# FFN feature reads split into half-blocks and issued up to two pairs ahead, with one landing semaphore per buffer and half

A Trainium2 kernel in raw Bass, reviewed for correctness before it was run.

## The reference

~~~python
import numpy as np
import jax
import jax.numpy as jnp
def _softmax(x, axis=-1):
    return jax.nn.softmax(x, axis=axis)
def _gelu(x):
    return jax.nn.gelu(x, approximate=True)
def _silu(x):
    return jax.nn.silu(x)
def _sigmoid(x):
    return jax.nn.sigmoid(x)
def _layernorm(x, axis=-1, eps=1e-05):
    m = jnp.mean(x, axis=axis, keepdims=True)
    v = jnp.var(x, axis=axis, keepdims=True)
    return (x - m) / jnp.sqrt(v + eps)
def _scatter_add(tgt, idx, src, axis=0):
    return tgt.at[idx].add(src)
def _segment_sum(src, seg, n):
    return jax.ops.segment_sum(src, seg, n)
kernel_name = 'mk_hybrid_d1_jaxref_r8_db9910'
def setup_inputs(seed: int=0):
    np.random.seed(seed)
    _w = jnp.asarray
    def _L0_attn_a_setup():
        import jax, jax.numpy as jnp
        import numpy as np
        D_MODEL = 256
        NUM_HEADS = 16
        DK = D_MODEL // NUM_HEADS
        key = jax.random.key(seed)
        kx, kq, kk, kv, ko = jax.random.split(key, 5)
        s = 1.0 / np.sqrt(D_MODEL)
        return {'x': jax.random.normal(kx, (4, 256, D_MODEL), dtype=jnp.float32), 'Wq': jax.random.normal(kq, (D_MODEL, D_MODEL), dtype=jnp.float32) * s, 'Wk': jax.random.normal(kk, (D_MODEL, D_MODEL), dtype=jnp.float32) * s, 'Wv': jax.random.normal(kv, (D_MODEL, D_MODEL), dtype=jnp.float32) * s, 'Wo': jax.random.normal(ko, (D_MODEL, D_MODEL), dtype=jnp.float32) * s}
    _L0_attn_a_in = _L0_attn_a_setup()
    def _L0_attn_b_setup():
        import jax, jax.numpy as jnp
        import numpy as np
        B, L, H, NH = (2, 256, 256, 16)
        K = H // NH
        EPS = 1e-05
        SCALE = K ** (-0.5)
        def _gla(q, k, v, g):
            def step(S, xs):
                q_t, k_t, v_t, g_t = xs
                S = jnp.exp(g_t)[:, :, None] * S + k_t[:, :, None] * v_t[:, None, :]
                o_t = jnp.einsum('bk,bkv->bv', q_t, S)
                return (S, o_t)
            S0 = jnp.zeros((q.shape[0], q.shape[2], v.shape[2]), dtype=q.dtype)
            xs = (jnp.swapaxes(q, 0, 1), jnp.swapaxes(k, 0, 1), jnp.swapaxes(v, 0, 1), jnp.swapaxes(g, 0, 1))
            _, o = jax.lax.scan(step, S0, xs)
            return jnp.swapaxes(o, 0, 1)
        key = jax.random.key(seed)
        k0, k1, k2, k3, k4 = jax.random.split(key, 5)
        std = 0.02
        return {'hidden_states': jax.random.normal(k0, (B, L, H), dtype=jnp.float32), 'Wq': jax.random.normal(k1, (K, H), dtype=jnp.float32) * std, 'Wk': jax.random.normal(k2, (K, H), dtype=jnp.float32) * std, 'Wog': jax.random.normal(k3, (H, H), dtype=jnp.float32) * std, 'Wig': jax.random.normal(k4, (H, H), dtype=jnp.float32) * std, 'g_weight': jnp.ones((H,), dtype=jnp.float32)}
    _L0_attn_b_in = _L0_attn_b_setup()
    def _L0_ffn_setup():
        import jax, jax.numpy as jnp
        import numpy as np
        HIDDEN = 256
        INTER = 1024
        COMPRESSION = 128.9
        def _n_ctrl(out_size, in_size):
            return max(16, int(out_size * in_size / COMPRESSION))
        def _catmull_rom_grid(n_ctrl, n_samples):
            t = np.linspace(0.0, n_ctrl - 1.0, n_samples, dtype=np.float64)
            i = np.clip(np.floor(t).astype(np.int64), 0, n_ctrl - 2)
            f = (t - i).astype(np.float32)
            idx = np.stack([np.clip(i + k, 0, n_ctrl - 1) for k in (-1, 0, 1, 2)], axis=0)
            return (jnp.asarray(idx.astype(np.int32)), jnp.asarray(f))
        def spline_reconstruct(control_points, out_size, in_size):
            n = out_size * in_size
            idx, f = _catmull_rom_grid(control_points.shape[0], n)
            p0, p1, p2, p3 = (control_points[idx[0]], control_points[idx[1]], control_points[idx[2]], control_points[idx[3]])
            f2 = f * f
            f3 = f2 * f
            w = 0.5 * (2.0 * p1 + (p2 - p0) * f + (2.0 * p0 - 5.0 * p1 + 4.0 * p2 - p3) * f2 + (3.0 * p1 - p0 - 3.0 * p2 + p3) * f3)
            return w.reshape(out_size, in_size)
        key = jax.random.key(seed)
        k0, k1, k2, k3 = jax.random.split(key, 4)
        hidden_states = jax.random.normal(k0, (4, 256, HIDDEN), dtype=jnp.float32)
        gate_cp = jax.random.normal(k1, (_n_ctrl(INTER, HIDDEN),), dtype=jnp.float32) * 0.02
        up_cp = jax.random.normal(k2, (_n_ctrl(INTER, HIDDEN),), dtype=jnp.float32) * 0.02
        down_cp = jax.random.normal(k3, (_n_ctrl(HIDDEN, INTER),), dtype=jnp.float32) * 0.02
        return {'hidden_states': hidden_states, 'gate_cp': gate_cp, 'up_cp': up_cp, 'down_cp': down_cp}
    _L0_ffn_in = _L0_ffn_setup()
    _d = {'L0_attn_a_x': _L0_attn_a_in['x'], 'L0_attn_a_Wq': _L0_attn_a_in['Wq'], 'L0_attn_a_Wk': _L0_attn_a_in['Wk'], 'L0_attn_a_Wv': _L0_attn_a_in['Wv'], 'L0_attn_a_Wo': _L0_attn_a_in['Wo'], 'L0_attn_b_Wq': _L0_attn_b_in['Wq'], 'L0_attn_b_Wk': _L0_attn_b_in['Wk'], 'L0_attn_b_Wog': _L0_attn_b_in['Wog'], 'L0_attn_b_Wig': _L0_attn_b_in['Wig'], 'L0_attn_b_g_weight': _L0_attn_b_in['g_weight'], 'L0_ffn_gate_cp': _L0_ffn_in['gate_cp'], 'L0_ffn_up_cp': _L0_ffn_in['up_cp'], 'L0_ffn_down_cp': _L0_ffn_in['down_cp']}
    _x0 = _d['L0_attn_a_x']
    _d['L0_attn_a_x'] = jax.random.normal(jax.random.fold_in(jax.random.key(seed), 1), (16, 256, 256), dtype=_x0.dtype)
    del _x0
    return _d
def reference(L0_attn_a_x, L0_attn_a_Wq, L0_attn_a_Wk, L0_attn_a_Wv, L0_attn_a_Wo, L0_attn_b_Wq, L0_attn_b_Wk, L0_attn_b_Wog, L0_attn_b_Wig, L0_attn_b_g_weight, L0_ffn_gate_cp, L0_ffn_up_cp, L0_ffn_down_cp):
    def _L0_attn_a_ref(x, Wq, Wk, Wv, Wo):
        import jax, jax.numpy as jnp
        import numpy as np
        D_MODEL = 256
        NUM_HEADS = 16
        DK = D_MODEL // NUM_HEADS
        B, S, D = x.shape
        H, dk = (NUM_HEADS, DK)
        q = (x @ Wq.T).reshape(B, S, H, dk).transpose(0, 2, 1, 3)
        k = (x @ Wk.T).reshape(B, S, H, dk).transpose(0, 2, 1, 3)
        v = (x @ Wv.T).reshape(B, S, H, dk).transpose(0, 2, 1, 3)
        scores = jnp.einsum('bhqd,bhkd->bhqk', q, k) / jnp.sqrt(jnp.float32(dk))
        causal = jnp.tril(jnp.ones((S, S), dtype=bool))
        scores = jnp.where(causal, scores, jnp.finfo(scores.dtype).min)
        probs = jax.nn.softmax(scores, axis=-1)
        attn = jnp.einsum('bhqk,bhkd->bhqd', probs, v)
        attn = attn.transpose(0, 2, 1, 3).reshape(B, S, D)
        return attn @ Wo.T
    def _L0_attn_b_ref(hidden_states, Wq, Wk, Wog, Wig, g_weight):
        import jax, jax.numpy as jnp
        import numpy as np
        B, L, H, NH = (2, 256, 256, 16)
        K = H // NH
        EPS = 1e-05
        SCALE = K ** (-0.5)
        def _gla(q, k, v, g):
            def step(S, xs):
                q_t, k_t, v_t, g_t = xs
                S = jnp.exp(g_t)[:, :, None] * S + k_t[:, :, None] * v_t[:, None, :]
                o_t = jnp.einsum('bk,bkv->bv', q_t, S)
                return (S, o_t)
            S0 = jnp.zeros((q.shape[0], q.shape[2], v.shape[2]), dtype=q.dtype)
            xs = (jnp.swapaxes(q, 0, 1), jnp.swapaxes(k, 0, 1), jnp.swapaxes(v, 0, 1), jnp.swapaxes(g, 0, 1))
            _, o = jax.lax.scan(step, S0, xs)
            return jnp.swapaxes(o, 0, 1)
        x = hidden_states
        q = x @ Wq.T
        k_sig = jax.nn.sigmoid(x @ Wk.T)
        q = jax.nn.silu(q) * SCALE
        gf = jax.nn.log_sigmoid(-k_sig)
        o = _gla(q, k_sig, x, gf)
        go = o @ Wog.T + x @ Wig.T
        rms = o * jax.lax.rsqrt(jnp.mean(o * o, axis=-1, keepdims=True) + EPS) * g_weight
        return rms * go * jax.nn.sigmoid(go)
    def _L0_ffn_ref(hidden_states, gate_cp, up_cp, down_cp):
        import jax, jax.numpy as jnp
        import numpy as np
        HIDDEN = 256
        INTER = 1024
        COMPRESSION = 128.9
        def _n_ctrl(out_size, in_size):
            return max(16, int(out_size * in_size / COMPRESSION))
        def _catmull_rom_grid(n_ctrl, n_samples):
            t = np.linspace(0.0, n_ctrl - 1.0, n_samples, dtype=np.float64)
            i = np.clip(np.floor(t).astype(np.int64), 0, n_ctrl - 2)
            f = (t - i).astype(np.float32)
            idx = np.stack([np.clip(i + k, 0, n_ctrl - 1) for k in (-1, 0, 1, 2)], axis=0)
            return (jnp.asarray(idx.astype(np.int32)), jnp.asarray(f))
        def spline_reconstruct(control_points, out_size, in_size):
            n = out_size * in_size
            idx, f = _catmull_rom_grid(control_points.shape[0], n)
            p0, p1, p2, p3 = (control_points[idx[0]], control_points[idx[1]], control_points[idx[2]], control_points[idx[3]])
            f2 = f * f
            f3 = f2 * f
            w = 0.5 * (2.0 * p1 + (p2 - p0) * f + (2.0 * p0 - 5.0 * p1 + 4.0 * p2 - p3) * f2 + (3.0 * p1 - p0 - 3.0 * p2 + p3) * f3)
            return w.reshape(out_size, in_size)
        gate_w = spline_reconstruct(gate_cp, INTER, HIDDEN)
        up_w = spline_reconstruct(up_cp, INTER, HIDDEN)
        down_w = spline_reconstruct(down_cp, HIDDEN, INTER)
        gate = jnp.einsum('bsh,ih->bsi', hidden_states, gate_w)
        up = jnp.einsum('bsh,ih->bsi', hidden_states, up_w)
        inter = jax.nn.silu(gate) * up
        return jnp.einsum('bsi,hi->bsh', inter, down_w)
    x = L0_attn_a_x
    x = x + _L0_attn_a_ref(_layernorm(x, axis=-1), L0_attn_a_Wq, L0_attn_a_Wk, L0_attn_a_Wv, L0_attn_a_Wo)
    x = x + _L0_ffn_ref(_layernorm(x, axis=-1), L0_ffn_gate_cp, L0_ffn_up_cp, L0_ffn_down_cp)
    x = x + _L0_attn_b_ref(_layernorm(x, axis=-1), L0_attn_b_Wq, L0_attn_b_Wk, L0_attn_b_Wog, L0_attn_b_Wig, L0_attn_b_g_weight)
    x = x + _L0_ffn_ref(_layernorm(x, axis=-1), L0_ffn_gate_cp, L0_ffn_up_cp, L0_ffn_down_cp)
    return x
_drawn_inputs = setup_inputs
def setup_inputs(seed=0):
    import zlib
    import numpy as np
    out = dict(_drawn_inputs(seed))
    spreads = {'L0_attn_b_g_weight': (1.0, 0.2)}
    factors = {'L0_attn_b_Wog': 2.934}
    for name, (base, spread) in spreads.items():
        noise = np.random.default_rng([zlib.crc32(name.encode()), seed]).standard_normal(out[name].shape)
        drawn = base * np.exp(spread * noise) if base else spread * noise
        out[name] = jnp.asarray(drawn.astype(out[name].dtype))
    for name, factor in factors.items():
        out[name] = (out[name] * factor).astype(out[name].dtype)
    return out
~~~

## The kernel before

This version passed the check below.

Parts that the change does not touch are left out, as marked.

~~~python
from contextlib import ExitStack
import numpy as np
import concourse.bass as bass
from concourse import mybir
ACT = mybir.ActivationFunctionType
ALU = mybir.AluOpType
AX = mybir.AxisListType
F32 = mybir.dt.float32
F32R = mybir.dt.float32r
BF16 = mybir.dt.bfloat16
P = 128
B = 16
S = 256
D = 256
NT = B * S // P
TB = S // P
CT = D // P
H = 16
DK = D // H
HH = 8
NP = H // 2
EPS = 1e-5
NEG = -3.0e38
INTER = 1024
MT = INTER // P
N_CTRL = 2033
WIN = 6
FRONT = 2
BACK = 3
N_CP = FRONT + N_CTRL + BACK
NF = 42
NFX = 3 * NF
NB = 14
FSTEP = P + 1
FROWS = 3 * FSTEP
KG = 16
GROUPS = (0, 16, 32, 64, 96)
CROSS = 48
NEAR = (64, 96)
GR = 112
AM = 3 * P
GROW = 2.0 ** 60
BIG = 3.0e38
LEAD = 2
LAG = 4
BEHIND = 3
WDN = D + 4
HALF = 64
K_S = 3 * DK
K_ST = K_S + 2
PR = HH // 2
# ... lines 52 to 55 left out
def spline_features():
# ... lines 57 to 65 left out
    ]
    rows = np.arange(n) // D
    base = 127 * (rows // 64) + 2 * (rows % 64) - FRONT
    phi = np.zeros((n, WIN))
    for k in range(4):
# ... lines 71 to 113 left out
def build(nc, x, a_wq, a_wk, a_wv, a_wo, b_wq, b_wk, b_wog, b_wig, g_weight, cpw_in, psi_in, feat_in, mom_in,
          starts, out):
    outer = ExitStack()
    with outer:
        def sb(name, shape, dt, where=outer):
            return where.enter_context(nc.sbuf_tensor(name, shape, dt))
        sems = {}
        def sem(name):
            sems[name] = outer.enter_context(nc.semaphore(name))
            return sems[name]
        bank = [outer.enter_context(nc.psum_tensor(f"bank{n}", [P, 512], F32)) for n in range(4)]
        pair_a = outer.enter_context(nc.psum_tensor("pair_a", [P, 2, 512], F32))
        pair_b = outer.enter_context(nc.psum_tensor("pair_b", [P, 2, 512], F32))
# ... lines 127 to 129 left out
        X = sb("X", [P, NT, D], F32)
# ... lines 131 to 144 left out
        quarter = sb("quarter", [P, 1], F32)
        cst = sb("cst", [NFX, 2, MT, P], F32R)
        wd_hi = sb("wd_hi", [P, MT, D], F32R)
        wd_lo = sb("wd_lo", [P, MT, D], F32R)
# ... lines 149 to 167 left out
        with ExitStack() as at:
# ... lines 169 to 180 left out
            V = sb("V", [P, 2, TB, H, 32], F32, at)
# ... lines 182 to 190 left out
        with ExitStack() as ft:
            stk = sb("stk", [P, 2, MT, 2 * S], F32R, ft)
            xr = sb("xr", [P, 2 * TB, D], F32, ft)
            fs = sb("fs", [P, 2, 3, 2 * S], F32R, ft)
# ... lines 195 to 220 left out
        wdx = nc.dram_tensor("wdx", [INTER + 1, D], F32, kind="Internal").ap()
        fx = nc.dram_tensor("fx", [2, 3 * FROWS + P, 2 * S], F32, kind="Internal").ap()
# ... lines 223 to 243 left out
        a_bn, a_mv, a_ve = counted("a_bn", 2), counted("a_mv", 2), counted("a_ve", 1)
        a_xn = counted("a_xn", 2)
        a_xl = counted("a_xl", 1)
        a_qkl = counted("a_qkl", 2)
        a_mx = counted("a_mx", NP)
        a_m = counted("a_m", 4)
        a_mh, a_ml = counted("a_mh", 2), counted("a_ml", 2)
        a_rd, a_at = counted("a_rd", 2), counted("a_at", 2)
        a_atl = counted("a_atl", 1)
        a_res = counted("a_res", 1)
        by_dve = [a_bn, a_mv, a_ve, a_xn, a_xl, a_qkl, a_mx, a_m, a_mh, a_ml, a_rd, a_at, a_atl, a_res]
        a_rs, a_pm = counted("a_rs", 1), counted("a_pm", NP)
        by_pool = [a_rs, a_pm]
        a_xh, a_qkh = counted("a_xh", 1), counted("a_qkh", 2)
        a_v, a_e = counted("a_v", 1), counted("a_e", NP)
        a_o, a_ath = counted("a_o", 2), counted("a_ath", 1)
        by_act = [a_xh, a_qkh, a_v, a_e, a_o, a_ath]
        a_xT, a_qkp, a_vp = counted("a_xT", 1), counted("a_qkp", 2), counted("a_vp", 1)
        a_sp, a_mT, a_stp = counted("a_sp", NP), counted("a_mT", 2), counted("a_stp", NP)
        a_pv, a_ot, a_atT, a_y = counted("a_pv", NP), counted("a_ot", 2), counted("a_atT", 1), counted("a_y", 1)
        by_pe = [a_xT, a_qkp, a_vp, a_sp, a_mT, a_stp, a_pv, a_ot, a_atT, a_y]
        N_STACK = 6
        a_stk = [counted(f"a_stk{h}", 16 * N_STACK) for h in range(2)]
        a_md = [counted(f"a_md{h}", 64) for h in range(2)]
        passed_dve, passed_pool = sem("passed_dve"), sem("passed_pool")
        passed_act, passed_sp = sem("passed_act"), sem("passed_sp")
        s_out = sem("out_stored")
        def ffn_semaphores():
            f = Signals()
            def own(n, count):
                return counted(f"f_{n}", count)
            f.bn, f.mv, f.nm, f.ve = own("bn", 4), own("mv", 4), own("nm", 1), own("ve", 1)
            f.xl, f.ml = own("xl", CT), own("ml", 1)
            f.up, f.il, f.res = own("up", MT), own("il", MT), own("res", 2)
            f.dve = [f.bn, f.mv, f.nm, f.ve, f.xl, f.ml, f.up, f.il, f.res]
            f.rs, f.mr = own("rs", 1), own("mr", 1)
            f.pool = [f.rs, f.mr]
            f.xn, f.xh, f.mh = own("xn", 4), own("xh", CT), own("mh", 1)
            f.si, f.ih = own("si", MT), own("ih", MT)
            f.act = [f.xn, f.xh, f.mh, f.si, f.ih]
            f.xT, f.mp = own("xT", CT), own("mp", 1)
            f.gp, f.upp, f.dp = own("gp", MT), own("upp", MT), own("dp", MT + 1)
            f.pe = [f.xT, f.mp, f.gp, f.upp, f.dp]
            f.xw, f.mw, f.ld = own("xw", 64), own("mw", 32), own("ld", 16 * MT)
            f.sp = [f.xw, f.mw, f.ld]
            return f
        f_ = ffn_semaphores()
        def gla_semaphores():
            f = Signals()
            def own(n, count=1):
                return counted(f"g_{n}", count)
            f.bn, f.mv, f.nm, f.ve, f.xl = own("bn", 2), own("mv", 2), own("nm"), own("ve"), own("xl")
            f.sf, f.rc, f.sb, f.qd, f.kd = own("sf"), own("rc", 2), own("sb"), own("qd"), own("kd")
            f.am, f.vs = own("am"), own("vs")
            f.dve = [f.bn, f.mv, f.nm, f.ve, f.xl, f.sf, f.rc, f.sb, f.qd, f.kd, f.am, f.vs]
            f.rs, f.mr = own("rs"), own("mr")
            f.rr, f.mu, f.res = own("rr"), own("mu", 2), own("res")
            f.pool = [f.rs, f.mr, f.rr, f.mu, f.res]
            f.xn, f.xh, f.gh, f.qs, f.kt, f.ks = own("xn", 2), own("xh"), own("gh"), own("qs"), own("kt"), own("ks")
            f.dt, f.de = own("dt"), own("de")
            f.wh, f.sq, f.rm, f.gs = own("wh"), own("sq", 2), own("rm", 2), own("gs")
            f.act = [f.xn, f.xh, f.gh, f.qs, f.kt, f.ks, f.dt, f.de, f.wh, f.sq, f.rm, f.gs]
            f.xT, f.qk, f.xw, f.ap, f.gi, f.o = own("xT"), own("qk"), own("xw"), own("ap"), own("gi"), own("o", 2)
            f.pe = [f.xT, f.qk, f.xw, f.ap, f.gi, f.o]
            return f
        g_ = gla_semaphores()
        def lead(eng, owned):
            for s in owned:
                eng.sem_inc(s, LEAD * per[s.name])
        def upto(s, b, k):
            return per[s.name] * (b + LEAD) + k
        def mm3(pe, dst, l_hi, l_lo, r_hi, r_lo, first, last):
            pe.matmul(dst, l_hi, r_hi, start=first, stop=False)
            pe.matmul(dst, l_hi, r_lo, start=False, stop=False)
            return pe.matmul(dst, l_lo, r_hi, start=False, stop=last)
        x_t = x.rearrange("b (t p) c -> p (b t) c", p=P)
        out_t = out.rearrange("b (t p) c -> p (b t) c", p=P)
        bank_y4 = bank_y[:, :].rearrange("p (t h w) -> p t h w", t=TB, h=HH)
        def run_periods(eng, period):
            period(0, 0, 0, prev=False)
            for b in range(1, B - 3):
                period(b, b // 2, b % 2)
            period(B - 3, B // 2 - 2, 1, nxt3=False)
            period(B - 2, B // 2 - 1, 0, nxt2=False, nxt3=False)
            period(B - 1, B // 2 - 1, 1, nxt=False, nxt2=False, nxt3=False)
        PAIRS = B // 2
        READY = (4, 7, 10)
        def group(n, after):
# ... lines 332 to 357 left out
        def stack_rows(eng, u, h, r):
            for a in range(2):
                src = slice(HALF * a, HALF * a + HALF)
                rows = slice(HALF * a + DK * r, HALF * a + DK * r + DK)
                slots = slice(2 * r, 2 * r + 2) if r < 2 else slice(0, 4, 3)
                to, of = stack[rows, u, h].bitcast(F32), stage[src, h, slots, :].bitcast(F32)
                if r < 2:
                    to, of = to.rearrange("p i k s -> p i (k s)"), of.rearrange("p k s -> p (k s)")
# ... lines 366 to 374 left out
        def _(sp):
# ... lines 376 to 382 left out
            def stack_half(b, u, h):
                sp.wait_ge(a_qkh, upto(a_qkh, b, h + 1))
                sp.sem_inc(passed_sp, 1)
                sp.wait_ge(a_qkl, upto(a_qkl, b, h + 1))
                sp.sem_inc(passed_sp, 1)
                sp.wait_ge(a_stp, upto(a_stp, b - 2, 4 * h + 4))
                for r in range(3):
# ... lines 390 to 413 left out
                sp.wait_ge(s_wdn, 5)
                sp.dma_start(wdx[0:INTER].rearrange("(n p) d -> p n d", p=P),
                             wdn[:, :, :, 0:D].rearrange("p q h d -> p (q h) d")).then_inc(s_wdx, 16)
                sp.dma_start(wdx[INTER:INTER + 1], wdn[0:1, 0, 0, 0:D]).then_inc(s_wdx, 16)
            def load_down(groups):
                sp.wait_ge(s_wdx, 32)
                for k in groups:
                    sp.dma_start(wd_lo[8 * k:8 * k + 8, :, :].bitcast(F32),
                                 wdx[64 * k + 1:64 * k + 65].rearrange("(m j) d -> j m d", j=8)).then_inc(s_wd, 16)
            def period(b, j, u, prev=True, nxt=True, nxt2=True, nxt3=True):
                if b < B - 4:
                    ahead = bass.ds(TB * (b + 4), TB)
                    sp.dma_start(X[:, ahead, :], x_t[:, ahead, :]).then_inc(s_x[3], 16)
                max_rows(b, u, 1)
                if nxt2:
                    stack_half(b + 2, u, 0)
                if nxt and not nxt2:
                    load_down(range(KG // 2))
                if nxt:
                    max_rows(b + 1, 1 - u, 0)
                if nxt2:
                    stack_half(b + 2, u, 1)
                if b in (1, 2):
                    sp.wait_ge(s_zero, 1)
                    sp.dma_start(copies[b - 1, :, D, :].rearrange("v (p k) -> v p k", k=32),
                                 zeros[48 * (b - 1):48 * b, :]).then_inc(s_zeros, 16)
                if b == 3:
                    sp.wait_ge(s_c, 24)
                    sp.dma_start(feat.rearrange("p r c -> p (r c)"), feat_in).then_inc(s_feat, 16)
                if b == 8:
                    store_down()
                if nxt and not nxt2:
                    f1_write_x(0, 0)
                    f1_write_moments(0, 0)
                    load_down(range(KG // 2, KG))
            copies = fx[:, 0:3 * FROWS, :].rearrange("u (v q) t -> u v q t", q=FROWS)
            def ffn(base, store, first):
                def write(u, slot, at, n, landed):
                    sp.dma_start(copies[u, 0:2, at:at + n, :].rearrange("v p t -> p v t"),
                                 fs[0:n, :, slot, :].bitcast(F32)).then_inc(landed, 16)
                    sp.dma_start(copies[u, 2, at:at + n, :], fs[0:n, 0, slot, :].bitcast(F32)).then_inc(landed, 16)
                def write_x(g, u):
                    sp.wait_ge(f_.xl, upto(f_.xl, base + g, CT))
                    sp.wait_ge(f_.ld, upto(f_.ld, base + g - 2, 16 * MT))
                    for c in range(CT):
                        write(u, c, P * c, P, f_.xw)
                def write_moments(g, u):
                    sp.wait_ge(f_.ml, upto(f_.ml, base + g, 1))
                    write(u, CT, 2 + 2 * FSTEP, P - 2, f_.mw)
                def read(g, u):
                    sp.wait_ge(f_.xw, upto(f_.xw, base + g, 64))
                    sp.wait_ge(f_.mw, upto(f_.mw, base + g, 32))
                    sp.wait_ge(f_.upp, upto(f_.upp, base + g - 1, 1))
                    for m in range(MT):
                        at = 2 + KG * m
                        rows = fx[u, at:at + 9 * FSTEP, :].rearrange("(r q) t -> r q t", q=FSTEP)[:, 0:NB, :]
                        sp.dma_start(stk[0:NFX, u, m, :].bitcast(F32), rows).then_inc(f_.ld, 16)
                def period(g, u, prev=True, nxt=True, nxt2=True, nxt3=True):
                    if nxt2 and prev:
                        write_x(g + 2, u)
                    if nxt:
                        read(g + 1, 1 - u)
                    if prev:
                        store(g - 1)
                    else:
                        first()
                    if nxt2:
                        write_moments(g + 2, u)
                return write_x, write_moments, read, run_pairs(period)
            def store(g):
                sp.wait_ge(f_.res, upto(f_.res, g + PAIRS, 2))
                sp.dma_start(out_t[:, bass.ds(2 * TB * g, 2 * TB), :],
                             X[:, bass.ds(2 * TB * g, 2 * TB), :]).then_inc(s_out, 16)
            def load_gla_constants():
                sp.wait_ge(a_res, upto(a_res, B - 1, 1))
                sp.dma_start(gw_row[:, :], g_weight.rearrange("(o c) -> o c", o=1).to_broadcast([P, D])
                             ).then_inc(s_gload, 16)
                sp.dma_start(win[:, :, :], starts).then_inc(s_gload, 16)
            f1_write_x, f1_write_moments, f1_read, run_f1 = ffn(0, lambda g: None, load_gla_constants)
            f2_write_x, f2_write_moments, f2_read, run_f2 = ffn(PAIRS, store, lambda: None)
            run_periods(sp, period)
            f1_write_x(1, 1)
            sp.wait_ge(s_zeros, 32)
            sp.wait_ge(a_stp, upto(a_stp, B - 2, NP))
            f1_read(0, 0)
            f1_write_moments(1, 1)
            f1_write_x(2, 0)
            sp.wait_ge(a_stp, upto(a_stp, B - 1, NP))
            run_f1(sp)
            f2_write_x(0, 0)
            f2_write_moments(0, 0)
            f2_read(0, 0)
            f2_write_x(1, 1)
            f2_write_moments(1, 1)
            f2_write_x(2, 0)
            run_f2(sp)
            for h in range(2):
                sp.wait_ge(f_.res, upto(f_.res, 2 * PAIRS - 1, h + 1))
                tok = slice(TB * (B - 2 + h), TB * (B - 1 + h))
                sp.dma_start(out_t[:, tok, :], X[:, tok, :]).then_inc(s_out, 16)
            sp.wait_ge(s_out, 16 * (PAIRS + 1))
        @block.gpsimd
        def _(pool):
            pool.memset(ident[:, :], 0.0).then_inc(s_ident, 1)
            pool.wait_ge(s_ident, 1)
            pool.affine_select(out=ident[:, :], in_=ident[:, :], compare_op=ALU.not_equal, fill=1.0, base=0,
                               pattern=[[-1, P]], channel_multiplier=1).then_inc(s_ident, 1)
            pool.wait_ge(s_ident, 2)
            pool.tensor_copy(ident16[:, :], ident[:, :]).then_inc(s_ident, 1)
            pool.memset(half_neg[:, :], -0.5).then_inc(s_const, 1)
            lead(pool, by_pool + f_.pool + g_.pool)
            def ones_rows(u, a):
                rows = slice(HALF * a + 2 * DK, HALF * a + HALF)
                pool.memset(stack[rows, u, :, :, 1].bitcast(F32), 1.0).then_inc(s_stack, 1)
                pool.wait_ge(s_stack, 2 * u + a)
            def rstd(b, u):
                pool.wait_ge(a_ve, upto(a_ve, b, 1))
                pool.tensor_tensor(rs[:, u, :], ve[:, u, :], half_neg[:, 0:TB], ALU.pow).then_inc(a_rs, 1)
            def mask(b, p):
                pool.wait_ge(a_e, upto(a_e, b, p + 1))
                pool.sem_inc(passed_pool, 1)
                diag = prob[:, p % 4, :, 0:2 * P].rearrange("p h (t q) -> p h t q", t=2)
                pool.affine_select(out=diag, in_=diag, compare_op=ALU.is_ge, fill=0.0, base=0,
                                   pattern=[[0, 2], [0, 2], [1, P]], channel_multiplier=-1).then_inc(a_pm, 1)
            def factor_piece(n):
                w, k = divmod(n, 8)
                if n == 0:
                    pool.wait_ge(s_cp, 32)
                    pool.wait_ge(s_prep_ps, 7)
                else:
                    pool.wait_ge(s_c, n)
                if k < 4:
                    m = slice(2 * k, 2 * k + 2)
                    pool.tensor_tensor(prod[:, m], psi[:, m], cpw[:, w, m].rearrange("p m (o k) -> p m o k", o=1)
                                       .to_broadcast([P, 2, NF, WIN]), ALU.mult).then_inc(s_c, 1)
                elif k < 6:
                    m = slice(4 * (k - 4), 4 * (k - 4) + 4)
                    pool.tensor_tensor(prod[:, m, :, 0:3], prod[:, m, :, 0:3], prod[:, m, :, 3:6],
# ... lines 552 to 620 left out
            def g_residual(n):
# ... lines 622 to 625 left out
                pool.wait_ge(g_.mu, upto(g_.mu, n, 2))
                pool.sem_inc(passed_pool, 1)
                tok = X[:, bass.ds(TB * n, TB), :]
                pool.tensor_tensor(tok, tok, scaled, ALU.add).then_inc(g_.res, 1)
# ... lines 630 to 662 left out
        def _(pe):
# ... lines 664 to 706 left out
            def scores(b, u, p, both=False):
# ... lines 708 to 712 left out
                for t, at_col in ((1, 0), (0, S)):
                    for n in range(2):
                        rows = slice(HALF * n, HALF * n + K_S)
                        pe.matmul(dst[:, n, at_col:at_col + S], stack[rows, u, h, p % PR, 0, P * t:P * t + P],
                                  stack[rows, u, h, p % PR, 1, :], start=(t == 1), stop=False,
                                  tile_position=(HALF * n, 0))
                return dst
            def hide_future(dst):
                for half in range(2):
                    for n in range(2):
                        rows = slice(HALF * n, HALF * n + HALF)
                        blocks = dst[:, n, P:3 * P].rearrange("p (b k) -> p b k", b=2)
                        keys = ident16[rows, rows].rearrange("p (o k) -> p o k", o=1).to_broadcast([HALF, 2, HALF])
                        i = pe.matmul(blocks[:, :, HALF * half:HALF * half + HALF], causal_neg[rows, n, half, :],
                                      keys, start=False, stop=half == 1, tile_position=(HALF * n, 0))
                i.then_inc(a_sp, 1)
            def turn_max(b, h):
# ... lines 730 to 733 left out
            def shifted(b, u, p):
# ... lines 735 to 738 left out
                for t, at_col in ((1, 0), (0, S)):
                    for n in range(2):
                        rows = slice(HALF * n, HALF * n + K_ST)
                        i = pe.matmul(pair_a[:, n, at_col:at_col + S], stack[rows, u, h, p % PR, 1, P * t:P * t + P],
                                      stack[rows, u, h, p % PR, 0, :], start=True, stop=True,
                                      tile_position=(HALF * n, 0))
                i.then_inc(a_stp, 1)
# ... lines 746 to 782 left out
            def turn_factors(n):
                w, half = divmod(n, 2)
                pe.wait_ge(s_c, 25 + w)
                for k in range(4):
                    i = pe.transpose(factor_bank[n % 2][0:NFX, P * k:P * k + P],
                                     cx[:, w, 4 * half + k].rearrange("p c f -> p (c f)").bitcast(F32), ident[:, :])
                i.then_inc(s_ct, 1)
            def turn_down(half):
                for k in range(4):
                    i = pe.transpose(factor_bank[half][0:NF, P * k:P * k + P], cd[:, 4 * half + k, :], ident[:, :])
                i.then_inc(s_ct, 1)
            def down_rows(n):
                half, c = divmod(n, 2)
                if n == 0:
                    pe.wait_ge(s_feat, 16)
                    pe.wait_ge(s_ce, 6)
                for k in range(4):
                    i = pe.matmul(factor_bank[n % 2][:, P * k:P * k + P], feat[:, 4 * half + k, P * c:P * c + P],
                                  cdT[:, 4 * half + k, :], start=True, stop=True)
                i.then_inc(s_ct, 1)
            pe.wait_ge(s_ident, 3)
# ... lines 804 to 920 left out
                        elif nxt:
                            pe.wait_ge(f_.ml, upto(f_.ml, 0, 1))
                        pe.wait_ge(a_res, upto(a_res, b - 2, 1))
                        proj_out(b - 1)
                    if not nxt:
                        if p == 0:
                            pe.wait_ge(a_mx, upto(a_mx, B - 1, NP))
                        if p in (1, 5):
                            if p == 5:
                                pe.wait_ge(f_.ml, upto(f_.ml, 1, 1))
                            for c in range(CT):
                                f1_turn(1 + p // 4, c, pair_b[:, c, :])
                        if p == 3:
                            f1_moments(1, pair_b[:, 0, :])
            run_attention = period
            def ffn(base, ahead, tail, first):
                def turn_in(g, c, dst):
                    pe.wait_ge(f_.xn, upto(f_.xn, base + g, 4))
                    for t in range(2 * TB):
                        i = pe.transpose(dst[:, P * t:P * t + P], xr[:, t, P * c:P * c + P],
                                         ident[:, :])
                    i.then_inc(f_.xT, 1)
                def moments(g, dst):
                    pe.wait_ge(s_moml, 1)
                    pe.wait_ge(f_.xl, upto(f_.xl, base + g, CT))
                    for c in range(CT):
                        i = mm3(pe, dst[:, :], mom_hi[:, c, :], mom_lo[:, c, :], fs[:, 0, c, :], fs[:, 1, c, :],
                                c == 0, c == CT - 1)
                    i.then_inc(f_.mp, 1)
                def down(g, m):
                    pe.wait_ge(f_.il, upto(f_.il, base + g, m + 1))
                    for t in range(2 * TB):
                        if m == 0 and t % TB == 0:
                            pe.wait_ge(f_.res, upto(f_.res, base + g - 1, 1 + t // TB))
                        tok = slice(P * t, P * t + P)
                        dst = (bank_o, bank_y)[t // TB][:, D * (t % TB):D * (t % TB) + D]
                        i = mm3(pe, dst, in_hi[:, m % LAG, tok], in_lo[:, m % LAG, tok], wd_hi[:, m, :], wd_lo[:, m, :],
                                m == 0 and t % TB == 0, m == MT - 1 and t % TB == TB - 1)
                        if m == MT - 1 and t == TB - 1:
                            i.then_inc(f_.dp, 1)
                    i.then_inc(f_.dp, 1)
                def period(g, u, prev=True, nxt=True, nxt2=True, nxt3=True):
                    for m in range(MT):
                        if m == 0:
                            pe.wait_ge(f_.ld, upto(f_.ld, base + g, 16 * MT))
                        pe.wait_ge(f_.si, upto(f_.si, base + g, m - 1))
                        pe.matmul(pair_a[:, m % 2, :], cst[:, 0, m, :], stk[0:NFX, u, m, :], start=True,
                                  stop=True).then_inc(f_.gp, 1)
                        pe.wait_ge(f_.up, upto(f_.up, base + g, m - 1))
                        pe.matmul(pair_b[:, m % 2, :], cst[:, 1, m, :], stk[0:NFX, u, m, :], start=True,
                                  stop=True).then_inc(f_.upp, 1)
                        if not prev:
                            first(m)
                        if m == BEHIND and nxt2:
                            moments(g + 2, bank_t)
                        if m == MT - 1 and nxt3:
                            pe.wait_ge(f_.ml, upto(f_.ml, base + g + 2, 1))
                            turn_in(g + 3, 0, bank_t)
                            turn_in(g + 3, 1, bank_p)
                        if m >= BEHIND or prev:
                            down(g if m >= BEHIND else g - 1, (m - BEHIND) % MT)
                        if nxt and not nxt2:
                            ahead(m)
                        if not nxt:
                            tail(m)
                def run():
                    run_pairs(period)(pe)
                    for m in range(MT - BEHIND, MT):
                        down(PAIRS - 1, m)
                return turn_in, moments, run
            def g_turn(n, u, dst=bank_t):
                pe.wait_ge(g_.xn, upto(g_.xn, n, 2))
                pe.wait_ge(g_.xl, upto(g_.xl, n - 1, 1))
                for c in range(CT):
                    for t in range(TB):
                        i = pe.transpose(dst[:, S * c + P * t:S * c + P * t + P], gx[u][:, t, P * c:P * c + P],
                                         ident[:, :])
                i.then_inc(g_.xT, 1)
            def g_project(n, u):
                pe.wait_ge(g_.xl, upto(g_.xl, n, 1))
                pe.wait_ge(g_.qs, upto(g_.qs, n - 1, 1))
                pe.wait_ge(g_.kt, upto(g_.kt, n - 1, 1))
                for w in range(2):
                    for c in range(CT):
                        i = mm3(pe, bank_p[0:GR, S * w:S * w + S], wqk_hi[:, w, c, :], wqk_lo[:, w, c, :],
                                gT_hi[:, u, c, :], gT_lo[:, u, c, :], c == 0, c == CT - 1)
                i.then_inc(g_.qk, 1)
            def g_products(n):
                pe.wait_ge(g_.kd, upto(g_.kd, n, 1))
                pe.wait_ge(g_.qd, upto(g_.qd, n, 1))
                pe.wait_ge(g_.am, upto(g_.am, n - 1, 1))
                for at, rows, k, q in ((0, GR, 0, 0), (P, CROSS, 0, 1), (2 * P, GR, 1, 1)):
                    k, q = slice(P * k, P * k + P), slice(P * q, P * q + P)
                    i = pe.matmul(pair_a[:, 0, at:at + P], qk[0:rows, 1, k], qk[0:rows, 0, q], start=True, stop=True)
                i.then_inc(g_.ap, 1)
            def g_values(n, u):
                pe.wait_ge(g_.xl, upto(g_.xl, n, 1))
                pe.wait_ge(g_.wh, upto(g_.wh, n - 1, 1))
                for t in range(TB):
                    for c in range(CT):
                        tok = slice(P * t, P * t + P)
                        i = mm3(pe, pair_a[:, 1, D * t:D * t + D], gT_hi[:, u, c, tok], gT_lo[:, u, c, tok],
                                wog[0][:, c, :], wog[1][:, c, :], c == 0, c == CT - 1)
                i.then_inc(g_.xw, 1)
            def g_gate_in(n, u):
                pe.wait_ge(g_.rm, upto(g_.rm, n - 2, 2))
# ... lines 1027 to 1114 left out
        def _(act):
# ... lines 1116 to 1168 left out
            def store_factors(n):
                w, half = divmod(n, 2)
                act.wait_ge(s_ct, n + 1)
                act.activation(cst[:, w, 4 * half:4 * half + 4, :],
                               factor_bank[n % 2][0:NFX, :].rearrange("p (m k) -> p m k", m=4), ACT.Copy).then_inc(s_ce, 1)
            def store_down(half):
                act.wait_ge(s_ct, 5 + half)
                act.activation(cdT[:, 4 * half:4 * half + 4, :],
                               factor_bank[half][0:NF, :].rearrange("p (m k) -> p m k", m=4),
                               ACT.Copy).then_inc(s_ce, 1)
            def spread_rows(n):
                half, c = divmod(n, 2)
                blocks = slice(4 * half, 4 * half + 4)
                act.wait_ge(s_ct, 7 + n)
                src = factor_bank[n % 2][:, :].rearrange("p (m k j) -> p m k j", m=4, j=8)
# ... lines 1184 to 1191 left out
            def high_down(n):
                act.wait_ge(s_wd, 256)
                rows = slice(2 * n, 2 * n + 2)
                act.activation(wd_hi[:, rows, :], wd_lo[:, rows, :].bitcast(F32), ACT.Copy).then_inc(s_wdh, 1)
            def high_stack(b, h):
                act.wait_ge(a_qkh, upto(a_qkh, b, h + 1))
# ... lines 1198 to 1275 left out
            def ffn(base, ahead, tail, first):
                def normalise4(g, tiles=range(2 * TB)):
                    act.wait_ge(f_.mr, upto(f_.mr, base + g, 1))
                    act.wait_ge(f_.xT, upto(f_.xT, base + g - 1, CT))
                    act.sem_inc(passed_act, 1)
                    for t in tiles:
                        act.activation(xr[:, t, :], X[:, bass.ds(2 * TB * g + t, 1), :], ACT.Identity,
                                       bias=fnmr[:, t:t + 1], scale=frs[:, t:t + 1]).then_inc(f_.xn, 1)
                def high_x(g, c, src):
                    act.wait_ge(f_.xT, upto(f_.xT, base + g, c + 1))
                    act.wait_ge(f_.xw, upto(f_.xw, base + g - 1, 64))
                    act.activation(fs[:, 0, c, :], src[:, :], ACT.Copy).then_inc(f_.xh, 1)
                def high_moments(g, src):
                    act.wait_ge(f_.mp, upto(f_.mp, base + g, 1))
                    act.wait_ge(f_.mw, upto(f_.mw, base + g - 1, 32))
                    act.activation(fs[:, 0, CT, :], src[:, :], ACT.Copy).then_inc(f_.mh, 1)
                def silu(g, m):
# ... lines 1293 to 1333 left out
            def g_norm(n, u):
                act.wait_ge(g_.mr, upto(g_.mr, n, 1))
                act.wait_ge(g_.xT, upto(g_.xT, n - 2, 1))
                act.wait_ge(g_.gh, upto(g_.gh, n - 2, 1))
                act.sem_inc(passed_act, 1)
                for t in range(TB):
                    act.activation(gx[u][:, t, :], X[:, bass.ds(TB * n + t, 1), :], ACT.Identity,
# ... lines 1341 to 1354 left out
            def g_decays(n, u):
                act.wait_ge(g_.dt, upto(g_.dt, n, 1))
                for rows, cut in (((0, 32), P), ((32, CROSS), 0), ((NEAR[0], GR), 64)):
                    to, of = dec[rows[0]:rows[1], u], dt[rows[0]:rows[1]]
                    if cut:
                        to, of = (v.rearrange("p (w s) -> p w s", s=cut)[:, :, 1:] for v in (to, of))
                    i = act.activation(to, of, ACT.Copy, bias=0.5, scale=-0.5)
                i.then_inc(g_.de, 1)
            def g_high_values(n, u):
                act.wait_ge(g_.xw, upto(g_.xw, n, 1))
                act.wait_ge(g_.o, upto(g_.o, n - 2, 2))
                act.activation(val[:, u, :, D:2 * D], pair_a[:, 1, :].rearrange("p (t c) -> p t c", t=TB),
# ... lines 1367 to 1451 left out
        def _(dve):
            dve.memset(stack[2 * DK:HALF, 0, :, :, 1].bitcast(F32), 1.0).then_inc(s_ones, 1)
            lead(dve, by_dve + f_.dve + g_.dve)
            def stats(b, u):
                for t in range(TB):
                    dve.bn_stats(st[:, u, t, :], X[:, bass.ds(TB * b + t, 1), :]).then_inc(a_bn, 1)
                dve.wait_ge(a_bn, upto(a_bn, b, TB))
                dve.sem_inc(passed_dve, 1)
                for t in range(TB):
                    dve.bn_aggr(mv[:, u, t, :], st[:, u, t, :]).then_inc(a_mv, 1)
# ... lines 1462 to 1630 left out
            def low_down(n):
                dve.wait_ge(s_wdh, n + 1)
                rows = slice(2 * n, 2 * n + 2)
                dve.tensor_tensor(wd_lo[:, rows, :], wd_lo[:, rows, :].bitcast(F32), wd_hi[:, rows, :].bitcast(F32),
                                  ALU.subtract).then_inc(s_wdl, 1)
            def ffn(base, ahead, tail, first):
# ... lines 1637 to 1639 left out
                def mean_rest(g):
                    dve.wait_ge(f_.bn, upto(f_.bn, base + g, 4))
                    dve.sem_inc(passed_dve, 1)
                    for t in range(2 * TB):
                        dve.bn_aggr(fmv[:, t, :], fst[:, t, :]).then_inc(f_.mv, 1)
# ... lines 1645 to 1660 left out
                def gated(g, m):
                    dve.wait_ge(f_.upp, upto(f_.upp, base + g, m + 1))
                    dve.wait_ge(f_.si, upto(f_.si, base + g, m + 1))
                    dve.wait_ge(f_.ih, upto(f_.ih, base + g, m - 1))
# ... lines 1665 to 1705 left out
            def g_stats(n, u):
                for t in range(TB):
                    dve.bn_stats(st[:, u, t, :], X[:, bass.ds(TB * n + t, 1), :]).then_inc(g_.bn, 1)
                dve.wait_ge(g_.bn, upto(g_.bn, n, TB))
                dve.sem_inc(passed_dve, 1)
                for t in range(TB):
                    dve.bn_aggr(mv[:, u, t, :], st[:, u, t, :]).then_inc(g_.mv, 1)
# ... lines 1713 to 1819 left out
def kernel(**inputs):
# ... lines 1821 to 1830 left out
    for n, name in enumerate(("gate", "up", "down")):
        cps[n, FRONT:FRONT + N_CTRL] = inputs[f"L0_ffn_{name}_cp"]
    rows = np.stack([spline_rows(m) % INTER for m in range(MT)], axis=1)
    first = 127 * (rows // 64) + 2 * (rows % 64)
    points = cps[:, first[:, :, None] + np.arange(WIN)]
    arrays["control_points"] = np.ascontiguousarray(points.transpose(1, 0, 2, 3).reshape(P, 3 * MT * WIN))
# ... lines 1837 to 1839 left out
    args = [nc.dram_tensor(n, a.shape, mybir.dt.from_np(a.dtype), kind="ExternalInput").ap()
            for n, a in arrays.items()]
    result = nc.dram_tensor("result", (B, S, D), F32, kind="ExternalOutput").ap()
# ... lines 1843 to 1845 left out
~~~

## The change

The FFN loads `stk[:, u]` from the DRAM copy `fx[u]` in eight DMAs per pair, and previously issued them one pair ahead in a single batch. This version cuts the batch into two halves of four blocks. Each half is issued as soon as the up-projection matmuls of the pair two earlier have released those blocks. Four landing semaphores, one per buffer and half, let batches overlap without mixing their counts, and TensorE waits at blocks 0 and 4 only for the half it is about to use.

~~~diff
--- before.py
+++ after.py
@@ -283,10 +283,11 @@
             f.act = [f.xn, f.xh, f.mh, f.si, f.ih]
             f.xT, f.mp = own("xT", CT), own("mp", 1)
             f.gp, f.upp, f.dp = own("gp", MT), own("upp", MT), own("dp", MT + 1)
             f.pe = [f.xT, f.mp, f.gp, f.upp, f.dp]
-            f.xw, f.mw, f.ld = own("xw", 64), own("mw", 32), own("ld", 16 * MT)
-            f.sp = [f.xw, f.mw, f.ld]
+            f.xw, f.mw = own("xw", 64), own("mw", 32)
+            f.ld = [[own(f"ld{u}{half}", 4 * MT) for half in range(2)] for u in range(2)]
+            f.sp = [f.xw, f.mw] + f.ld[0] + f.ld[1]
             return f
         f_ = ffn_semaphores()
         def gla_semaphores():
             f = Signals()
@@ -453,33 +454,37 @@
                                  fs[0:n, :, slot, :].bitcast(F32)).then_inc(landed, 16)
                     sp.dma_start(copies[u, 2, at:at + n, :], fs[0:n, 0, slot, :].bitcast(F32)).then_inc(landed, 16)
                 def write_x(g, u):
                     sp.wait_ge(f_.xl, upto(f_.xl, base + g, CT))
-                    sp.wait_ge(f_.ld, upto(f_.ld, base + g - 2, 16 * MT))
+                    for half in range(2):
+                        sp.sem_inc(passed_sp, 1)
+                        sp.wait_ge(f_.ld[u][half], upto(f_.ld[u][half], base + g - 2 - u, 8 * MT))
                     for c in range(CT):
                         write(u, c, P * c, P, f_.xw)
                 def write_moments(g, u):
                     sp.wait_ge(f_.ml, upto(f_.ml, base + g, 1))
                     write(u, CT, 2 + 2 * FSTEP, P - 2, f_.mw)
-                def read(g, u):
+                def read(g, u, half):
                     sp.wait_ge(f_.xw, upto(f_.xw, base + g, 64))
                     sp.wait_ge(f_.mw, upto(f_.mw, base + g, 32))
-                    sp.wait_ge(f_.upp, upto(f_.upp, base + g - 1, 1))
-                    for m in range(MT):
+                    sp.sem_inc(passed_sp, 1)
+                    sp.wait_ge(f_.upp, upto(f_.upp, base + g - 2, MT // 2 * (half + 1)))
+                    for m in range(MT // 2 * half, MT // 2 * (half + 1)):
                         at = 2 + KG * m
                         rows = fx[u, at:at + 9 * FSTEP, :].rearrange("(r q) t -> r q t", q=FSTEP)[:, 0:NB, :]
-                        sp.dma_start(stk[0:NFX, u, m, :].bitcast(F32), rows).then_inc(f_.ld, 16)
+                        sp.dma_start(stk[0:NFX, u, m, :].bitcast(F32), rows).then_inc(f_.ld[u][half], 16)
                 def period(g, u, prev=True, nxt=True, nxt2=True, nxt3=True):
                     if nxt2 and prev:
                         write_x(g + 2, u)
-                    if nxt:
-                        read(g + 1, 1 - u)
+                    if nxt and prev:
+                        read(g + 1, 1 - u, 1)
                     if prev:
                         store(g - 1)
                     else:
                         first()
                     if nxt2:
                         write_moments(g + 2, u)
+                        read(g + 2, u, 0)
                 return write_x, write_moments, read, run_pairs(period)
             def store(g):
                 sp.wait_ge(f_.res, upto(f_.res, g + PAIRS, 2))
                 sp.dma_start(out_t[:, bass.ds(2 * TB * g, 2 * TB), :],
@@ -494,18 +499,24 @@
             run_periods(sp, period)
             f1_write_x(1, 1)
             sp.wait_ge(s_zeros, 32)
             sp.wait_ge(a_stp, upto(a_stp, B - 2, NP))
-            f1_read(0, 0)
+            for half in range(2):
+                f1_read(0, 0, half)
             f1_write_moments(1, 1)
             f1_write_x(2, 0)
             sp.wait_ge(a_stp, upto(a_stp, B - 1, NP))
+            for half in range(2):
+                f1_read(1, 1, half)
             run_f1(sp)
             f2_write_x(0, 0)
             f2_write_moments(0, 0)
-            f2_read(0, 0)
+            for half in range(2):
+                f2_read(0, 0, half)
             f2_write_x(1, 1)
             f2_write_moments(1, 1)
+            for half in range(2):
+                f2_read(1, 1, half)
             f2_write_x(2, 0)
             run_f2(sp)
             for h in range(2):
                 sp.wait_ge(f_.res, upto(f_.res, 2 * PAIRS - 1, h + 1))
@@ -960,10 +971,11 @@
                             i.then_inc(f_.dp, 1)
                     i.then_inc(f_.dp, 1)
                 def period(g, u, prev=True, nxt=True, nxt2=True, nxt3=True):
                     for m in range(MT):
-                        if m == 0:
-                            pe.wait_ge(f_.ld, upto(f_.ld, base + g, 16 * MT))
+                        if m % (MT // 2) == 0:
+                            landed = f_.ld[u][m // (MT // 2)]
+                            pe.wait_ge(landed, upto(landed, base + g - u, 8 * MT))
                         pe.wait_ge(f_.si, upto(f_.si, base + g, m - 1))
                         pe.matmul(pair_a[:, m % 2, :], cst[:, 0, m, :], stk[0:NFX, u, m, :], start=True,
                                   stop=True).then_inc(f_.gp, 1)
                         pe.wait_ge(f_.up, upto(f_.up, base + g, m - 1))
~~~

## The check

The check is the build for the chip, then a run in the instruction-level simulator with its race detector on. The run must end, and the outputs must be finite and agree with the reference within bounds. The ways it can end:

A. it passes
B. a data race: two accesses to the same memory (SBUF, PSUM or DRAM) that nothing orders, a PSUM bank conflict among them
C. a semaphore race: a wait that different increments can meet, or an increment or clear that is not ordered with a wait and can change what the wait sees
D. deadlock or hang: instructions wait on each other for ever, whether the build finds the cycle, the simulator stops, or the run times out
E. NaN or inf turns up in an output or on the way
F. wrong values: finite, but they differ from the reference by more than the check allows
G. a read of memory that was never written or still holds another tile's data, or an access out of bounds
H. the build refuses the kernel: no space, an operand or instruction that the hardware rules do not allow, or a check of the builder such as low-precision accumulation
I. the chip stops the program with an error

## The review, before the run

**Landing counts (`f_.ld[u][half]`).** Each semaphore has `per = 4 * MT = 32`, so `lead` gives 64. One half-read adds 4 × 16 = 64, once every two pairs.
- TensorE waits for `upto(landed, base + g - u, 8 * MT)` = 32(base+g−u+2)+64. That is 128 for g=0 and g=1, and 192 for g=2 and g=3.
- The second FFN's first pair needs 32·10+64 = 384 = 64 + 5·64, so the counts match.
- `write_x` waits with `base + g - 2 - u`. This is 64 (lead alone) for g=0,1, 128 for g=2,3, and 320 for the second FFN's first two pairs. All match.

**Each half read exactly once.** Pairs 0 and 1 are read before `run_f1`. Period 0 has `prev=False`, so it skips `read(1, 1, 1)`, and then issues `read(2, 0, 0)`. Period 1 issues `read(2, 0, 1)` and `read(3, 1, 0)`. Period 5 issues `read(7, 1, 0)` and period 6 issues `read(7, 1, 1)`. The second FFN repeats this. No half is missing or doubled.

**Mixed increments.** The Trainium skill's page "DMA: Bandwidth & Descriptors" warns that two in-flight DMAs on one semaphore can satisfy each other's waits. Here the next batch on `ld[u][half]` follows `upp(g, 4*(half+1))`, which follows TensorE's wait for the old batch. SP's own wait in `write_x(g + 2, u)` also precedes both new halves. `f1_read(1, 1, …)` waits for `xw` ≥ 256 with pair 2's writes already issued. Those writes needed `xl(2)`, and `high_x` for pair 2 first waits for `xw` of pair 1. The old steady loop relied on the same order.

**`stk` reuse.** `read(g+2, u, half)` overwrites blocks 4·half to 4·half+3 after 4 or 8 up matmuls of pair g. Each gate matmul precedes its up matmul in TensorE order. The Trainium skill's page "TensorE: Matmul & The Clock Gate" says matmuls complete in program order, and `a_stp` already depends on that.

**`fx` reuse.** `write_x(g+2, u)` waits for both halves of pair g. `write_moments(g+2, u)` follows it on SP. Reads still wait for `xw` and `mw`.

**Deadlock.** In period g, SP's last new wait needs `upp(g, 4)` and the moments of pair g+2. TensorE issues those moments at `m == BEHIND` = 3, before it needs `ld[u][1]` at m=4. That half was issued in SP's period g−1. The startup waits on `upp` are 4, 8, 12 and 16 against a lead of 16. The second FFN's largest is 80, exactly what the first leaves.

**Least trusted: early `f1_read(1, 1, half)`.** It used to wait for the first FFN up matmul. Its `upp` wait is now met by the lead; `a_stp(B-1, NP)` protects memory shared with the attention scope.
- `stack` indexes as [P, 2, 2, 4, 2, 256], or 32 KiB per partition with 16 KiB per `u`. `stk` has the same size and split.
- The unchanged gate on `f1_read(0, 0)` is `a_stp(B-2, NP)`, while attention for B−1 still runs. That implies `stk[0]` lies on `stack[0]`, hence `stk[1]` on `stack[1]`.
- The last reader of `stack[1]` is `shifted` of B−1, which `a_stp(B-1, NP)` covers.

`load_gla_constants` also loses the incidental wait on `upp`, but has its own on `a_res(B-1)`, the end of attention.

The early `f2_read(1, 1)` would be wrong only if GLA buffers shared `stk[1]`. The allocation is not shown, but the unchanged `f2_read(0, 0)` has no GLA wait either, which suggests no sharing.

**Other checks.**
- Three more semaphores leave the total below the 256 on the core, of which some are reserved.
- The list-valued `f_.ld` is indexed at every visible use, and `f.sp` is flat for `lead`.
- Shapes, row windows, zero rows (`s_zeros`) and arithmetic are unchanged, so numerics and uninitialised reads are as before.
- `passed_sp` only gains increments.

Chances: A 88%, B 5%, C 2%, D 2%, E 0.5%, F 1%, G 0.5%, H 0.9%, I 0.1%.

Forecast: A.

## The result

The version passed the check. It also gave the right result on a Trainium2 chip.

## An earlier try

An earlier version of this change failed with a semaphore race:

~~~text
SemaphoreRace: PE (I-15005) waits for semaphore $196 f_ld0 >= 256, which can be met by SP (I-648) (incremented it to 208), SP (I-649) (incremented it to 224), SP (I-650) (incremented it to 240), SP (I-651) (incremented it to 256) and also by SP (I-668) (incremented it to 272), SP (I-669) (incremented it to 288), SP (I-670) (incremented it to 304), SP (I-671) (incremented it to 320): on hardware the wait may pass after either.
~~~

From that version to this one:

~~~diff
--- before.py
+++ after.py
@@ -279,20 +279,20 @@
             f.rs, f.mr = own("rs", 1), own("mr", 1)
             f.pool = [f.rs, f.mr]
             f.xn, f.xh, f.mh = own("xn", 4), own("xh", CT), own("mh", 1)
             f.si, f.ih = own("si", MT), own("ih", MT)
             f.act = [f.xn, f.xh, f.mh, f.si, f.ih]
             f.xT, f.mp = own("xT", CT), own("mp", 1)
             f.gp, f.upp, f.dp = own("gp", MT), own("upp", MT), own("dp", MT + 1)
             f.pe = [f.xT, f.mp, f.gp, f.upp, f.dp]
             f.xw, f.mw = own("xw", 64), own("mw", 32)
-            f.ld = [own(f"ld{half}", 8 * MT) for half in range(2)]
-            f.sp = [f.xw, f.mw] + f.ld
+            f.ld = [[own(f"ld{u}{half}", 4 * MT) for half in range(2)] for u in range(2)]
+            f.sp = [f.xw, f.mw] + f.ld[0] + f.ld[1]
             return f
         f_ = ffn_semaphores()
         def gla_semaphores():
             f = Signals()
             def own(n, count=1):
                 return counted(f"g_{n}", count)
             f.bn, f.mv, f.nm, f.ve, f.xl = own("bn", 2), own("mv", 2), own("nm"), own("ve"), own("xl")
             f.sf, f.rc, f.sb, f.qd, f.kd = own("sf"), own("rc", 2), own("sb"), own("qd"), own("kd")
             f.am, f.vs = own("am"), own("vs")
@@ -450,32 +450,34 @@
             copies = fx[:, 0:3 * FROWS, :].rearrange("u (v q) t -> u v q t", q=FROWS)
             def ffn(base, store, first):
                 def write(u, slot, at, n, landed):
                     sp.dma_start(copies[u, 0:2, at:at + n, :].rearrange("v p t -> p v t"),
                                  fs[0:n, :, slot, :].bitcast(F32)).then_inc(landed, 16)
                     sp.dma_start(copies[u, 2, at:at + n, :], fs[0:n, 0, slot, :].bitcast(F32)).then_inc(landed, 16)
                 def write_x(g, u):
                     sp.wait_ge(f_.xl, upto(f_.xl, base + g, CT))
                     for half in range(2):
-                        sp.wait_ge(f_.ld[half], upto(f_.ld[half], base + g - 2, 8 * MT))
+                        sp.sem_inc(passed_sp, 1)
+                        sp.wait_ge(f_.ld[u][half], upto(f_.ld[u][half], base + g - 2 - u, 8 * MT))
                     for c in range(CT):
                         write(u, c, P * c, P, f_.xw)
                 def write_moments(g, u):
                     sp.wait_ge(f_.ml, upto(f_.ml, base + g, 1))
                     write(u, CT, 2 + 2 * FSTEP, P - 2, f_.mw)
                 def read(g, u, half):
                     sp.wait_ge(f_.xw, upto(f_.xw, base + g, 64))
                     sp.wait_ge(f_.mw, upto(f_.mw, base + g, 32))
+                    sp.sem_inc(passed_sp, 1)
                     sp.wait_ge(f_.upp, upto(f_.upp, base + g - 2, MT // 2 * (half + 1)))
                     for m in range(MT // 2 * half, MT // 2 * (half + 1)):
                         at = 2 + KG * m
                         rows = fx[u, at:at + 9 * FSTEP, :].rearrange("(r q) t -> r q t", q=FSTEP)[:, 0:NB, :]
-                        sp.dma_start(stk[0:NFX, u, m, :].bitcast(F32), rows).then_inc(f_.ld[half], 16)
+                        sp.dma_start(stk[0:NFX, u, m, :].bitcast(F32), rows).then_inc(f_.ld[u][half], 16)
                 def period(g, u, prev=True, nxt=True, nxt2=True, nxt3=True):
                     if nxt2 and prev:
                         write_x(g + 2, u)
                     if nxt and prev:
                         read(g + 1, 1 - u, 1)
                     if prev:
                         store(g - 1)
                     else:
                         first()
@@ -965,20 +967,20 @@
                         dst = (bank_o, bank_y)[t // TB][:, D * (t % TB):D * (t % TB) + D]
                         i = mm3(pe, dst, in_hi[:, m % LAG, tok], in_lo[:, m % LAG, tok], wd_hi[:, m, :], wd_lo[:, m, :],
                                 m == 0 and t % TB == 0, m == MT - 1 and t % TB == TB - 1)
                         if m == MT - 1 and t == TB - 1:
                             i.then_inc(f_.dp, 1)
                     i.then_inc(f_.dp, 1)
                 def period(g, u, prev=True, nxt=True, nxt2=True, nxt3=True):
                     for m in range(MT):
                         if m % (MT // 2) == 0:
-                            landed = f_.ld[m // (MT // 2)]
-                            pe.wait_ge(landed, upto(landed, base + g, 8 * MT))
+                            landed = f_.ld[u][m // (MT // 2)]
+                            pe.wait_ge(landed, upto(landed, base + g - u, 8 * MT))
                         pe.wait_ge(f_.si, upto(f_.si, base + g, m - 1))
                         pe.matmul(pair_a[:, m % 2, :], cst[:, 0, m, :], stk[0:NFX, u, m, :], start=True,
                                   stop=True).then_inc(f_.gp, 1)
                         pe.wait_ge(f_.up, upto(f_.up, base + g, m - 1))
                         pe.matmul(pair_b[:, m % 2, :], cst[:, 1, m, :], stk[0:NFX, u, m, :], start=True,
                                   stop=True).then_inc(f_.upp, 1)
                         if not prev:
                             first(m)
                         if m == BEHIND and nxt2:
~~~

## Why

**The landing counter decides it.** The earlier try had one semaphore per half, shared by both buffers: `own(f"ld{half}", 8 * MT)`, 64 per pair, so the lead is 128.
- Half 0 of pair 0 takes `f_ld0` to 192. Pair 1 takes it from 208 to 256, and pair 2 from 272 to 320. Those are the two sets of values in the message.
- TensorE's wait for `f_ld0 >= 256` is the one at block 0 of pair 1, since 64·(1+2)+64 = 256.
- Pair 2's half 0 is issued in SP's period 0 and waits for pair 2's own `f_.xw` and `f_.mw` and for `upp` of pair 0. Nothing puts it after TensorE's wait in period 1.
- Both batches could therefore be in flight on one counter, and pair 2's increments could stand in for pair 1's.

**What orders it now.** Pair 2 counts on `f_.ld[0][0]` and pair 1 on `f_.ld[1][0]`.
- The next batch on `f_.ld[1][0]` is pair 3's. Its read waits for `upto(f_.upp, base + g - 2, MT // 2 * (half + 1))`, which is 8·(1+2)+4 = 28, four up matmuls of pair 1.
- TensorE reaches those matmuls only after its own wait on `f_.ld[1][0]`.
- For SP's waits, `write_x(g + 2, u)` stands before both new half-reads in SP order.
- The same argument holds for half 1, with eight matmuls in place of four.

**The numbers.** One half-read adds 4 × 16 = 64 every second pair, which is twice `per` = 32. The lead is 64. TensorE's `upto(landed, base + g - u, 8 * MT)` gives 128 for pairs 0 and 1, and 192 for pairs 2 and 3. It gives 384 for the second FFN's first two, after four batches per counter in the first FFN.

A slip that drops `- u` from TensorE's wait would ask for 160 at pair 1 (not run). TensorE stands at the head of pair 1 with the counter at 128. SP stands at `write_moments(3, 1)`, which comes before pair 3's half 0 in its order and waits for moments that TensorE issues at block 3 of pair 1. TensorE would wait for SP's read, and SP for TensorE's matmuls.

**Reuse of `stk`.** The half-read replaces blocks 0–3 after four up matmuls and blocks 4–7 after eight. Each gate matmul stands before its up matmul in TensorE's stream, and the skill's tensor engine page says matmuls complete in program order. A wait of four for both halves would let blocks 4–7 be overwritten while still to be read (not run).

**Reuse of `fx`.** `write_x` waits for both halves of the pair two earlier. `write_moments` follows it on SP.

**The shared `f_.xw`.** It still counts both buffers. `high_x` waits for the previous pair's 64 before it refills `fs`, and `write_x` waits for `f_.xl`. So pair 2's writes are issued only after pair 1's have landed.

**The early `f1_read(1, 1, half)`.** Its `upp` waits, 12 and 16, are met by the lead of 16. In SP order it follows `sp.wait_ge(a_stp, upto(a_stp, B - 1, NP))`, which orders it after the last shifted scores matmuls of attention.

**What is not settled.**
- The passing version also adds `sp.sem_inc(passed_sp, 1)` in front of the new waits. No run shown has the new counters without it, so whether it was needed is not shown.
- Most of the allocation lines are left out. Which attention or GLA buffers share memory with `stk` is inferred; the pass shows no conflict, not the layout.
- No timing is shown, so any gain from the earlier reads is open.

## On a chip

The version also gave the right result on a Trainium2 chip, so little is left open here, though one right run does not cover every order in which DMAs may land. The skill's DMA page says the up to 16 engines of a DMA finish independently and that sharing one semaphore between DMAs in flight let stale data through on trn2, so a lucky run of the earlier counters could have looked right.

## The review in hindsight

The forecast was right. The deciding step was "Mixed increments", which showed that the next batch on `ld[u][half]` "follows `upp(g, 4*(half+1))`, which follows TensorE's wait for the old batch". That order is the one the earlier try lacked on its shared counter.

The count of 128, 192 and 384 against batches of 64 closed the second risk, a wait that is never met or is met too early. The startup `upp` waits of 4, 8, 12 and 16 were also worked out correctly against the lead.

The review did not say why the index `u` is needed. One counter per half, carried over pairs 0, 1 and 2, would have shown pair 2's batch issued before TensorE's wait for pair 1. That makes the counter the most delicate design choice, while the review gave least trust to the early `f1_read(1, 1, half)`, where its argument rested partly on an inferred layout. The added increments of `passed_sp` were noted only as harmless; their purpose was left unexamined.

## What to carry to other kernels

When DMA reads are issued further ahead, count how many batches can be in flight on each completion semaphore before the consumer's wait. If a later batch is ordered neither after that wait nor after the landing of the batch that the wait counts, its increments can meet it, as the earlier try showed; one semaphore per buffer and half, together with the read's wait on `upp`, kept the batches apart here. After such a split, work out lead, step and wait again for every parity, because each counter now advances only every second trip.
